# A change to a kernel

A Trainium2 kernel in raw Bass. Each change is traced through the code before it is run; then its result is given, and at the end why.

## The inputs

The reference program's inputs, by name, type and shape:

~~~text
x: float32 [1024, 768]
src: int32 [16384]
dst: int32 [16384]
L0_gnn_W1: float32 [768, 6144]
L0_gnn_a_src1: float32 [8, 768]
L0_gnn_a_dst1: float32 [8, 768]
L0_gnn_b1: float32 [6144]
L0_gnn_W2: float32 [6144, 768]
L0_gnn_a_src2: float32 [1, 768]
L0_gnn_a_dst2: float32 [1, 768]
L0_gnn_b2: float32 [768]
L1_gnn_W: float32 [768, 768]
L1_gnn_b: float32 [768]
~~~

## The kernel

This version passes the check below. Parts that the changes do not touch are left out, as marked.

~~~python
from contextlib import ExitStack
import concourse.bass as bass
from concourse import mybir
P = 128
F32 = mybir.dt.float32
F32R = mybir.dt.float32r
F16 = mybir.dt.float16
BF16 = mybir.dt.bfloat16
I32 = mybir.dt.int32
U8 = mybir.dt.uint8
U16 = mybir.dt.uint16
ALU = mybir.AluOpType
ACT = mybir.ActivationFunctionType
SLOPE = 0.2
EPS_DEN = 1e-16
EPS_LN = 1e-5
FAR = -1e38
XS = 1024.0
DIGIT = 4096
START = 16
def f32(ap):
    return ap.bitcast(F32)
# ... lines 23 to 27 left out
def network(nc, env):
# ... lines 29 to 32 left out
    N, D = x.shape
    E = src.shape[0]
    H = a_s1.shape[0]
    NT, KT = N // P, D // P
    HALF = N // 2
    DT = HALF // P
    CH = E // P
    CG = DIGIT // P
    NG = CH // CG
    RING = 8
    S = START
    assert CH == CG * NG and 2 * KT * H == CG * (NG - 1) and NT == 8 and KT == 6 and CG == 32
    with ExitStack() as ctx:
        def sb(name, shape, dt):
            return ctx.enter_context(nc.sbuf_tensor(name, shape, dt))
        sem = Sems(nc, ctx)
        ps = ctx.enter_context(nc.psum_tensor("ps", [P, 8, 512], F32))
# ... lines 50 to 55 stand in the diff
        work = sb("work", [P, 6, HALF], F32)
        a2 = sb("a2_rows", [P, 2, D], F32)
        xh = sb("xh", [P, NT, D], F16)
        xl = sb("xl", [P, NT, D], F16)
# ... lines 60 to 65 left out
        ones16 = sb("ones16", [P, P], F16)
# ... lines 67 to 70 left out
        b1u = sb("b1u", [P, 2, 8], F32)
        ta = sb("ta", [P, 2, HALF], F32)
        tb = sb("tb", [P, 2, HALF], F32)
# ... lines 74 to 76 left out
        rden = sb("rden", [P, HALF], F32)
        psum_high = sb("p_sums_high", [P, HALF], F32R)
        psum_low = sb("p_sums_low", [P, HALF], F32R)
        zt, ut, et = (work[:, 2 * i:2 * i + 2, :] for i in range(3))
        with ExitStack() as counting:
# ... lines 82 to 87 left out
            src_hot = early("src_hot", [P, RING, N], F16)
            iota = early("iota", [P, N], F16)
            wv = early("wv", [P, KT, D], F32)
            arow = early("arow", [P, 2, 2, D], F32)
            dst_hot = early("dst_hot", [P, RING, HALF], F16)
        ph, pl = [], []
        for i in range(2):
# ... lines 95 to 110 stand in the diff
        with ExitStack() as early_tail:
            def over(name, shape, dt):
                return early_tail.enter_context(nc.sbuf_tensor(name, shape, dt))
            over("pad_e0", [P, FIRST_TENANT + 54592], U8)
            hraw = over("h2_first_half", [P, DT, D], F32)
            over("pad_e1", [P, 12288], U8)
            mask2 = [over(f"mask2_{n}", [P, NT, HALF], BF16) for n in ("second", "first")][::-1]
        with ExitStack() as tail:
            def over(name, shape, dt):
                return tail.enter_context(nc.sbuf_tensor(name, shape, dt))
            over("pad_t0", [P, FIRST_TENANT], U8)
            h2h = [over("h2_high0", [P, DT, D + 2], F32R)]
            h2l = [over("h2_low0", [P, DT, D + 2], F32R)]
            over("pad_t1", [P, 3328], U8)
# ... lines 125 to 146 left out
        with ExitStack() as last_tail:
# ... lines 148 to 159 left out
            over("pad_g3", [P, 6208], U8)
            wgr = over("wg_raw", [P, 2, D], F32)
        clo = ct[:].bitcast(F16)
        def flat(ap):
            letters = "abcd"[:len(ap.shape) - 1]
            return ap.rearrange(f"p {' '.join(letters)} -> p ({' '.join(letters)})") if len(letters) > 1 else ap
        near = digits[:].bitcast(BF16)
        square = as_row[:].bitcast(BF16).rearrange("p (r n) -> p r n", n=HALF)
        lrow = flat(psums[:])[0:2 * H, :]
        edge_f = flat(ta[:])[:, 0:7 * CH].rearrange("p (c e) -> p c e", e=CH)
        edge_i = rden[:].bitcast(I32)[:, 0:2 * CH].rearrange("p (c e) -> p c e", e=CH)
        dst_low = rden[:].bitcast(I32)[:, 2 * CH:3 * CH]
        stat = flat(tb[:])[:, 0:9 * NT].rearrange("p (c t) -> p c t", t=NT)
# ... lines 173 to 178 stand in the diff
            return xT_front[:, k, :] if k < 4 else xT_back[:, k - 4, :]
        s_edges = sem("edges_loaded")
        s_x = sem("x_loaded")
        s_b1 = sem("b1_loaded")
        s_w = [sem(f"w_tile_loaded{k}") for k in range(KT)]
        s_a = [sem(f"a_rows_loaded{i}") for i in range(2)]
        s_const = sem("constants_made")
# ... lines 186 to 193 left out
        s_low = sem("low_digits")
# ... lines 195 to 212 left out
        s_addhi = sem("second_half_counts_added")
        s_near2 = sem("second_half_near_made")
# ... lines 215 to 220 stand in the diff
        m_rows = sem("logit_rows_stored")
        m_mask = sem("mask_half_loaded")
        m_a2 = sem("a2_rows_loaded")
# ... lines 224 to 247 left out
        m_zl = sem("z_low_done")
        m_w1 = [sem(f"w1_loaded{i}") for i in range(2)]
        m_w2 = [sem(f"w2_loaded{i}") for i in range(2)]
        m_w1h, m_w1l = sem("w1_high_done"), sem("w1_low_done")
        m_w2h, m_w2l = sem("w2_high_done"), sem("w2_low_done")
# ... lines 253 to 257 left out
        m_hh = sem("h_high_done")
        m_hl = sem("h_low_done")
        m_o = sem("h2_added")
        m_keep = sem("h2_half_copied")
# ... lines 262 to 275 left out
        t_raw = sem("h2_second_half_kept")
# ... lines 277 to 318 left out
        W2v = W2.rearrange("(c p) d -> p c d", p=P)
# ... lines 320 to 325 left out
        def counter(eng, u0):
            cache = {}
            def at(j, per, n):
                if isinstance(u0, int):
                    return (u0 + j) * per + n + S
                if per not in cache:
                    cache[per] = eng.snap(u0 * per)
                return cache[per] + (j * per + n + S)
            return at
# ... lines 335 to 414 left out
        def sync_tail(sp):
            sp.wait_ge(m_a2, 32)
# ... lines 417 to 445 left out
        def sp_pair(sp, u0):
            at = counter(sp, u0)
            for j in range(2):
                u = reg(sp, u0 + j)
                w1_at, w2_at, p_at, sum_at, last, max_at, spread_at = plan(u)
                if isinstance(u, int) and u == 0:
                    sp.wait_ge(m_top, DT + S)
                    sp.dma_start(as_row[:], logit_rows[1:2, :].to_broadcast([P, N])).then_inc(m_as, 16)
# ... lines 454 to 467 left out
                for t in range(last + 1):
# ... lines 469 to 475 left out
                        spread_sources(sp)
# ... lines 477 to 482 stand in the diff
            sp.dma_start(edge_i[:, 1, :], dst.rearrange("(p c) -> p c", p=P)).then_inc(s_edges, 16)
            for h in range(H):
                if h >= 2:
                    sp.wait_ge(s_v, 2 * KT * (h - 1))
                for sd, a in enumerate((a_s1, a_d1)):
                    sp.dma_start(arow[:, h % 2, sd, :], a[h:h + 1, :].to_broadcast([P, D])).then_inc(s_a[h % 2], 16)
# ... lines 489 to 494 stand in the diff
                sp.sem_inc(s, S)
            for s in m_abr:
# ... lines 497 to 512 stand in the diff
            for half in range(2):
# ... lines 514 to 517 left out
                if half == 0:
                    sp.wait_ge(m_keep, 6 + S)
                    sp.sem_inc(m_sp, 1)
                    sp.dma_start(h2_dram, work[:]).then_inc(m_store, 16)
# ... lines 522 to 524 left out
        def _(pool):
            pool.memset(half_col, 0.5 - 0.75 / DIGIT).then_inc(s_const, 1)
            pool.iota(iota[:], pattern=[[1, N]], base=0, channel_multiplier=0,
                      allow_small_or_imprecise_dtypes=True).then_inc(s_const, 1)
            pool.memset(ident[:], 0.0).then_inc(s_const, 1)
            pool.wait_ge(s_const, 3)
            pool.affine_select(out=ident[:], in_=ident[:], compare_op=ALU.not_equal, fill=1.0, base=0,
# ... lines 532 to 537 stand in the diff
            dve.wait_ge(s_high, NT * g + b + 1)
            if g == 0:
# ... lines 540 to 544 left out
            dve.scalar_tensor_tensor(out=out, in0=high, scalar=float(DIGIT), in1=ps[:, b, :], op0=ALU.mult,
                                     op1=ALU.add).then_inc(s_low, 1)
        def add_counts(dve, g, b, part):
            dve.wait_ge(s_low, NT * g + b + 1)
            if g >= 2:
                dve.wait_ge(s_add, NT * (g - 2) + b + 1)
            return dve.tensor_tensor(ct[:, b, part], ct[:, b, part], digits[:, b, part], ALU.add)
        def add_second_half(dve, b):
            dve.wait_ge(s_high, NT * (NG - 1) + b + 1)
            add_counts(dve, NG - 1, b, slice(HALF, N)).then_inc(s_addhi, 1)
        def averages(dve, n):
            if n == 0:
                dve.wait_ge(s_xsum, NT)
                dve.tensor_scalar(stat[:, 1, :], stat[:, 0, :], -1.0 / D, None, ALU.mult).then_inc(s_stat, 1)
# ... lines 559 to 577 left out
        def w_sum(dve, q):
# ... lines 579 to 582 left out
            if sd == 0:
                dve.wait_ge(s_w[k], 16 * (h + 1))
            if q >= 2:
                dve.wait_ge(s_v, q - 1)
            dve.tensor_tensor_reduce(v_junk[:, q % 2, :], wv[:, k, :], arow[:, h % 2, sd, :], 1.0, 0.0, ALU.mult,
                                     ALU.add, V[:, k, sd * H + h:sd * H + h + 1]).then_inc(s_v, 1)
        def count_edges(dve):
# ... lines 590 to 593 left out
            dve.tensor_scalar(edge_i[:, 0, :], edge_i[:, 1, :], HALF.bit_length() - 1, None,
                              ALU.logical_shift_right).then_inc(s_prep, 1)
            dve.wait_ge(s_prep, 3)
            dve.tensor_copy(edge_f[:, 1, :], dst_low).then_inc(s_prep, 1)
            dve.tensor_scalar(edge_f[:, 2, :], edge_i[:, 0, :], -float(DIGIT + 1), 1.0, ALU.mult,
                              ALU.add).then_inc(s_prep, 1)
            dve.wait_ge(s_const, 2)
            dve.wait_ge(s_prep, 5)
            def one_hots(c):
                slots_free(dve, c)
                if by_act(c):
                    dve.tensor_scalar(src_hot[:, c % RING, :], iota[:], edge_f[:, 0, c:c + 1], edge_f[:, 6, c:c + 1],
                                      ALU.is_equal, ALU.mult).then_inc(s_src, 1)
                else:
                    dve.tensor_scalar(src_hot[:, c % RING, :], iota[:], edge_f[:, 0, c:c + 1], None,
                                      ALU.is_equal).then_inc(s_src, 1)
                    dve.tensor_scalar(dst_hot[:, c % RING, :], iota[:, 0:HALF], edge_f[:, 1, c:c + 1],
                                      edge_f[:, 2, c:c + 1], ALU.is_equal, ALU.mult).then_inc(s_dst_v, 1)
# ... lines 612 to 659 left out
        def maxima_ab(dve, v, par):
# ... lines 661 to 670 left out
            dve.scalar_tensor_tensor(out=ab[par][:, 1, :], in0=ad, scalar=SLOPE, in1=top[:, 2, :],
                                     op0=ALU.mult, op1=ALU.subtract).then_inc(m_ab, 1)
# ... lines 673 to 683 left out
        def exponent_terms(dve, at, j, s, par, hv, first=False):
# ... lines 685 to 709 left out
        def exponent(dve, at, j, s, first=False, negated=False):
# ... lines 711 to 713 left out
        def weights(dve, at, j, s, tv, first=False):
            dve.wait_ge(m_exp, at(j, NT, s + 1))
            dve.tensor_tensor(slot(tb, s, first), slot(ta, s, first), ct[:, s, bass.ds(tv, HALF)],
                              ALU.mult).then_inc(m_p, 1)
        def weights_summed(dve, at, j, s, par):
# ... lines 719 to 727 left out
            dve.tensor_tensor(psums[:, par, :], before, tb[:, s % 2, :], ALU.add).then_inc(m_sum, 1)
        def weights_low(dve, at, j, s, par, first=False):
            dve.wait_ge(m_ph, at(j, NT, s + 1))
            dve.tensor_tensor(pl[par][:, s, :], slot(tb, s, first), ph[par][:, s, :], ALU.subtract)\
                .then_inc(m_pl, 1)
        def sum_low(dve, at, j, par):
            dve.wait_ge(m_sumhigh, at(j, 1, 1))
            dve.wait_ge(m_den, at(j, 1, 0))
            dve.tensor_tensor(psum_low[:], psums[:, par, :], f32(psum_high[:]), ALU.subtract)\
                .then_inc(m_sumlow, 1)
        def z_scaled(dve, at, j, k, source):
            dve.wait_ge(m_z, at(j, KT, k + 1))
            if k < 2:
                dve.wait_ge(m_zl, at(j, KT, 0))
                dve.wait_ge(m_rden, at(j, 1, 1))
            else:
                dve.wait_ge(m_zl, at(j, KT, k - 1))
# ... lines 745 to 759 stand in the diff
            dve.tensor_scalar(et[:, i % 2, :], ut[:, i % 2, :], 0.0, None, ALU.min).then_inc(m_neg, 1)
        def h_elu(dve, at, j, i):
            dve.wait_ge(m_eexp, at(j, KT, i + 1))
            dve.scalar_tensor_tensor(out=et[:, i % 2, :], in0=et[:, i % 2, :], scalar=-1.0, in1=ut[:, i % 2, :],
# ... lines 764 to 770 stand in the diff
            dve.wait_ge(m_as, 16 + S)
            for t in range(DT):
# ... lines 773 to 780 stand in the diff
                    exponent(dve, at, 0, s, first=True)
                if 1 <= s <= NT:
# ... lines 783 to 786 left out
                if s in (3, 5, 7, 9):
                    if s == 3:
                        dve.wait_ge(m_as, 32 + S)
                        dve.wait_ge(m_mkept, DT)
# ... lines 791 to 796 stand in the diff
                u = reg(dve, u0 + j)
                first = isinstance(u, int) and u == 0
# ... lines 799 to 803 left out
                for t in range(last + 1):
# ... lines 805 to 808 left out
                    if first and t == KT:
                        z_scaled(dve, at, j, 0, ps[:, 0, :])
                        exponent(dve, at, 1, 0, negated=True)
                        for n in range(KT):
                            if n + 1 < KT:
                                z_scaled(dve, at, j, n + 1, ps[:, n + 1, :])
                            z_low(dve, at, j, n)
                            if n == 0:
                                weights(dve, at, 1, 0, tv)
# ... lines 818 to 824 stand in the diff
                        dve.wait_ge(m_u, at(j, KT, -KT))
                        dve.tensor_copy(b1u[:, j, 0:KT], b1c[:, bass.ds(reg(dve, reg(dve, (u0 + j) % H) * KT), KT)])\
                            .then_inc(m_b1, 1)
                    if 0 <= k < KT and not first:
                        if k == 0:
                            dve.wait_ge(m_store, reg(dve, u // H) * 16 + S)
                        z_scaled(dve, at, j, k, bank[(k + 1) % 2])
                    if 0 <= i < KT:
                        h_negative(dve, at, j, i)
                    if t in w1_at and s is None:
                        w1_low(dve, at, j, w1_at[t])
# ... lines 836 to 868 left out
        def reduction(dve, kind, t):
# ... lines 870 to 872 left out
            if kind in ("as", "ad"):
                sd = ("as", "ad").index(kind)
                values = (hraw[:].rearrange("p t d -> p (t d)") if t < DT else flat(work[:]))
                dve.tensor_tensor_reduce(junk2[:, q % 2, :], values[:, t % DT * D:(t % DT + 1) * D], a2[:, sd, :], 1.0,
                                         0.0, ALU.mult, ALU.add, lc2[:, sd, t:t + 1]).then_inc(t_red, 1)
            else:
                n = ("first", "second").index(kind)
                row = ps[:, 5, :] if n == 1 and t < DT else asx[:]
                dve.tensor_tensor_reduce(junk2[:, q % 2, 0:HALF], mask2[n][:, t, :], row, 1.0, FAR,
                                         ALU.add, ALU.max, small2[:, n, t:t + 1]).then_inc(t_red, 1)
        def source_columns(dve, hf):
            c = slice(hf * DT, (hf + 1) * DT)
            dve.wait_ge(t_red, reduced("as", hf * DT + DT - 1))
            dve.tensor_scalar(lc2[:, 2, c], lc2[:, 0, c], -SLOPE, None, ALU.mult).then_inc(t_col, 1)
            dve.tensor_scalar(lc2[:, 3, c], lc2[:, 0, c], -1.0, None, ALU.mult).then_inc(t_col, 1)
        def score_maxima(dve, hf):
# ... lines 889 to 892 left out
            dve.tensor_tensor(small2[:, 3, c], small2[:, 2, c], lc2[:, 1, c], ALU.add).then_inc(t_small, 1)
            dve.wait_ge(t_small, 5 * hf + 2)
            dve.scalar_tensor_tensor(out=small2[:, 2, c], in0=small2[:, 3, c], scalar=SLOPE, in1=small2[:, 3, c],
                                     op0=ALU.mult, op1=ALU.max).then_inc(t_small, 1)
            dve.wait_ge(t_small, 5 * hf + 3)
            dve.scalar_tensor_tensor(out=ab2[hf][:, 1, :], in0=lc2[:, 1, c], scalar=SLOPE, in1=small2[:, 2, c],
                                     op0=ALU.mult, op1=ALU.subtract).then_inc(t_small, 1)
# ... lines 900 to 958 left out
        def x1_made(dve, t):
# ... lines 960 to 967 left out
            part = xt2[:, t, :].rearrange("p (b c) -> p b c", b=2)
# ... lines 969 to 1007 left out
        def vector_tail(dve):
# ... lines 1009 to 1060 left out
            dve.tensor_scalar(dinv[:, 0, :], root[:, 5, NT:2 * NT], XS, None, ALU.mult).then_inc(t_rs, 1)
            dve.tensor_scalar(dinv[:, 1, :], root[:, 5, NT:2 * NT], 1.0 / XS, None, ALU.mult).then_inc(t_rs, 1)
# ... lines 1063 to 1089 left out
            for t in range(NT):
                dve.tensor_tensor(xt2[:, t, :], xt2[:, t, :], b2row[:], ALU.add).then_inc(g_xb, 1)
            for k in range(KT):
                dve.wait_ge(g_wh, k + 1)
                dve.tensor_tensor(wgl[:, k, :], wgr[:, k % 2, :], f32(wgh[:, k, :]), ALU.subtract).then_inc(g_wl, 1)
            for n in range(2 * KT):
                hf, k = divmod(n, KT)
                dve.wait_ge(g_zh, n + 1)
                dve.tensor_tensor(z3l[:, k, hf * HALF:(hf + 1) * HALF], ps[:, k if hf == 0 else 6 + k % 2, :],
                                  f32(z3h[:, k, hf * HALF:(hf + 1) * HALF]), ALU.subtract).then_inc(g_zl, 1)
            for t in range(NT - 1):
                dve.wait_ge(g_o, t + 1)
                dve.wait_ge(g_xb, t + 1)
                part = xt2[:, t, :].rearrange("p (b c) -> p b c", b=2)
                dve.scalar_tensor_tensor(out=part, in0=ps[:, 2 * (t % 3):2 * (t % 3) + 2, 0:384],
                                         scalar=dinv[:, 1, t:t + 1], in1=part, op0=ALU.mult,
                                         op1=ALU.add).then_inc(g_y, 1)
            t = NT - 1
            for c in range(2):
                dve.wait_ge(g_o, t + c + 1)
                dve.wait_ge(g_xb, NT)
                part = xt2[:, t, c * 384:(c + 1) * 384]
                dve.scalar_tensor_tensor(out=part, in0=ps[:, 2 * (t % 3) + c, 0:384], scalar=dinv[:, 1, t:t + 1],
                                         in1=part, op0=ALU.mult, op1=ALU.add).then_inc(g_y, 1)
        @block.vector
        def _(dve):
            for s in (m_top, m_small, m_ab, m_terms, m_expo, m_p, m_pl, m_deneps, m_rden, m_zt, m_zl, m_w1l,
                      m_w2l, m_neg, m_elu, m_hl, m_keep, m_b1):
# ... lines 1118 to 1122 left out
            for half in range(2):
# ... lines 1124 to 1126 left out
                    dve_pair(dve, u0)
                if half == 0:
# ... lines 1129 to 1135 stand in the diff
            act.wait_ge(s_bank, NT * g + b + 1)
            if g >= 2:
                act.wait_ge(s_add, NT * (g - 2) + b + 1)
            out = ct[:, b, HALF:N] if g == 0 else digits[:, b, HALF:N]
            act.activation(out, ps[:, b, :], ACT.Relu, scale=-1.0 / DIGIT, bias=half_col).then_inc(s_high, 1)
        def square_of(act, n, c):
            if n >= 2:
                act.wait_ge(s_dst_a, n - 1)
            act.activation(square[:, n % 2, :], iota[:, 0:HALF], ACT.Square, bias=edge_f[:, 3, c:c + 1])\
                .then_inc(s_sq, 1)
        def target_hot(act, n, c):
            act.wait_ge(s_sq, n + 1)
# ... lines 1148 to 1154 stand in the diff
            for i, c in enumerate(chunks):
# ... lines 1156 to 1173 stand in the diff
                    act.activation(xt[:, n, :], xt[:, n, :], ACT.Identity, bias=stat[:, 1, n:n + 1]).then_inc(s_xc, 1)
                if n >= 1:
                    act.wait_ge(s_xc, n)
                    act.activation(xh[:, n - 1, :].bitcast(BF16), xt[:, n - 1, :], ACT.Square,
# ... lines 1178 to 1185 stand in the diff
                    act.activation(xt[:, n, :], xt[:, n, :], ACT.Relu, scale=stat[:, 8, n:n + 1]).then_inc(s_xr, 1)
# ... lines 1187 to 1198 stand in the diff
            for nh in range(2):
# ... lines 1200 to 1210 stand in the diff
            act.activation(lc02[:].rearrange("p t c -> p (t c)"), columns, ACT.Copy, scale=SLOPE).then_inc(s_lc, 1)
            act.activation(b1c[:], ps[:, 6, P:P + H * KT], ACT.Copy).then_inc(s_lc, 1)
            act.wait_ge(s_lc, 3)
            for n, scale in enumerate((-1.0, -SLOPE)):
                act.activation(lcn[:, n, :], lc[:, :, 1:2].rearrange("p t o -> p (t o)"), ACT.Copy, scale=scale)\
                    .then_inc(s_lc, 1)
            act.activation(rden[:, HALF - 1:HALF], ident[:, 0:1], ACT.Exp)
        def second_terms(act, s):
            at = counter(act, 1)
            if s >= 2:
                act.wait_ge(m_p, at(0, NT, s - 1))
            act.activation(ta[:, s % 2, :], ab_rows[1][:, 0, :], ACT.Relu, scale=-1.0, bias=lcn[:, 0, s:s + 1])
# ... lines 1223 to 1227 left out
        def exponential(act, at, j, s, first=False, negated=False):
# ... lines 1229 to 1231 left out
        def weights_high(act, at, j, s, par, first=False):
# ... lines 1233 to 1235 left out
            act.activation(ph[par][:, s, :], slot(tb, s, first), ACT.Copy).then_inc(m_ph, 1)
        def sum_high(act, at, j, par):
            act.wait_ge(m_sum, at(j, NT - 1, NT - 1))
            act.wait_ge(m_den, at(j, 1, 0))
            act.activation(psum_high[:], psums[:, par, :], ACT.Copy).then_inc(m_sumhigh, 1)
        def z_high(act, at, j, k):
            act.wait_ge(m_zt, at(j, KT, k + 1))
            if k == 0:
                act.wait_ge(m_h, at(j, KT, 0))
            act.activation(zh[:, k, :], zt[:, k % 2, :], ACT.Copy).then_inc(m_zh, 1)
# ... lines 1246 to 1262 stand in the diff
            act.activation(et[:, i % 2, :], et[:, i % 2, :], ACT.Exp).then_inc(m_eexp, 1)
        def h_high(act, at, j, i, first):
            act.wait_ge(m_elu, at(j, KT, i + 1))
# ... lines 1266 to 1272 stand in the diff
                act.wait_ge(m_top, t + 1 + S)
                act.activation(mask[:, t, :], ps[:, t, :].bitcast(BF16), ACT.Copy).then_inc(m_mkept, 1)
            act.wait_ge(m_terms, 1 + S)
            for a in range(2):
                act.activation(ab_rows[0][:, a, :], bank[1 - a], ACT.Copy).then_inc(m_fkept, 1)
            for s in range(NT + 2):
                if s < NT:
                    exponential(act, at, 0, s, first=True)
                if 1 <= s <= NT:
                    weights_high(act, at, 0, s - 1, 0, first=True)
# ... lines 1283 to 1288 stand in the diff
            def keep_second_mask(t):
                act.wait_ge(s_mp2, t + 1)
                act.activation(mask1[:, t, :], bank[1].bitcast(BF16), ACT.Copy, scale=-FAR, bias=FAR)\
# ... lines 1292 to 1297 left out
            z_high(act, at, 0, 0)
            keep_second_mask(1)
            exponential(act, at, 1, 0, negated=True)
            z_high(act, at, 0, 1)
# ... lines 1302 to 1339 left out
        def h2_high(act, t):
            hf, r = divmod(t, DT)
            values = flat(hraw[:]) if hf == 0 else flat(work[:])
            act.activation(h2h[hf][:, r, 0:D], values[:, r * D:(r + 1) * D], ACT.Copy).then_inc(t_hh, 1)
        def h2_extra(act, hf):
            one = ones16[:, 0:2].unsqueeze(1).to_broadcast([P, DT, 2])
            act.activation(h2h[hf][:, :, D:D + 2], one, ACT.Copy).then_inc(t_fix, 1)
            act.activation(h2l[hf][:, :, D:D + 2], one, ACT.Copy, scale=0.0).then_inc(t_fix, 1)
# ... lines 1348 to 1362 left out
        def negated_terms(act, n):
            hf, s = divmod(n, NT)
            if n == 0:
                act.wait_ge(t_abp, 1)
                act.wait_ge(t_col, 4)
                act.activation(tb2[:, 0, :], ps[:, 6, :], ACT.Relu, scale=-1.0, bias=lc2[:, 2, 0:1])                    .then_inc(t_tb, 1)
# ... lines 1369 to 1376 left out
            act.activation(tb2[:, n % 2, :], abr[hf][:, 1, :], ACT.Relu, scale=-1.0, bias=lc2[:, 2, s:s + 1])                .then_inc(t_tb, 1)
            act.activation(ta2[:, n % 2, :], abr[hf][:, 0, :], ACT.Relu, scale=-1.0, bias=lc2[:, 3, s:s + 1])                .then_inc(t_tb, 1)
        def counts_high(act, s):
# ... lines 1380 to 1384 left out
            act.activation(chi[s // DT][:, s % DT, :], ct[:, s, :], ACT.Copy).then_inc(t_ch, 1)
# ... lines 1386 to 1390 left out
        def scalar_tail(act):
            for b in range(6):
                act.wait_ge(t_bank, b + 1)
# ... lines 1394 to 1400 stand in the diff
            h2_extra(act, 1)
            act.wait_ge(t_row, 1)
            act.wait_ge(t_red, reduced("second", DT - 1))
            act.activation(asx[:], ps[:, 5, :], ACT.Copy).then_inc(t_rowk, 1)
            negated_terms(act, 0)
            act.activation(abr[0][:, 1, :], ps[:, 6, :], ACT.Copy).then_inc(t_abk, 1)
            for n in range(2 * NT):
                hf, s = divmod(n, NT)
                act.wait_ge(t_expo, n + 1)
                act.activation(ta2[:, n % 2, :], ta2[:, n % 2, :], ACT.Exp, scale=1.0 if n == 0 else -1.0)                    .then_inc(t_exp, 1)
                if n == 0:
                    act.activation(abr[0][:, 0, :], ps[:, 7, :], ACT.Copy).then_inc(t_abk, 1)
# ... lines 1413 to 1415 left out
                act.activation(p2h[hf][:, s, :], tb2[:, n % 2, :], ACT.Copy).then_inc(t_ph, 1)
# ... lines 1417 to 1433 left out
            for k in range(KT):
                act.wait_ge(g_w[k % 2], 16 * (k // 2 + 1))
                act.activation(wgh[:, k, :], wgr[:, k % 2, :], ACT.Copy).then_inc(g_wh, 1)
# ... lines 1437 to 1442 left out
        def _(act):
            act.wait_ge(s_edges, 32)
            act.dma_start(xt[:], x.rearrange("(t p) d -> p t d", p=P)).then_inc(s_x, 16)
            for s in (m_exp, m_ph, m_zh, m_w1h, m_w2h, m_u, m_eexp, m_hh):
# ... lines 1447 to 1450 left out
            for half in range(2):
# ... lines 1452 to 1455 left out
                if half == 0:
# ... lines 1457 to 1463 stand in the diff
            pe.wait_ge(s_src, c + 1)
# ... lines 1465 to 1467 left out
        def turn_x(pe, units):
            for i in units:
                k, nh = i // 2, i % 2
                pe.wait_ge(s_low, NT * (1 + i // 6) + i % 6 + 1)
# ... lines 1472 to 1474 left out
        def logits(pe):
            pe.wait_ge(s_v, 2 * KT * H)
            pe.wait_ge(s_low, NT * 3)
# ... lines 1478 to 1484 left out
        def count_products(pe, g):
            last = 4 if g < NG - 1 else RING
            steps = [(0, 1), *((j,) for j in range(2, CG - last)), tuple(range(CG - last, CG))]
            for step in steps:
                for b in range(NT):
                    if step[0] == 0 and g >= 1:
                        pe.wait_ge(s_low, NT * (g - 1) + b + 1)
# ... lines 1492 to 1505 left out
        def to_row(pe, out, columns):
            for t in range(DT):
                mm = pe.matmul(out[:, t * P:(t + 1) * P], columns[:, t:t + 1].to_broadcast([P, P]), ident[:],
# ... lines 1509 to 1517 left out
        def keep_warm_first(pe, products):
            pe.wait_ge(s_low, NT * NG)
            for n in range(products):
                pe.matmul(ps[:, 5, :], xh[:, 0, 0:P], xh[:, n % NT, 0:512], start=True, stop=True)
# ... lines 1522 to 1527 stand in the diff
                             ident[0:2 * H, 0:2 * H])
            pe.wait_ge(s_b1, 16)
            pe.transpose(ps[:, 6, P:P + H * KT], b1r, ident[0:H * KT, 0:H * KT]).then_inc(s_lcp, 1)
# ... lines 1531 to 1533 left out
            to_row(pe, bank[1], ab[0][:, 0, :])
            pe.wait_ge(s_lc, 3)
            to_row(pe, bank[0], ab[0][:, 1, :])
            keep_warm_first(pe, 14)
        def first_z(pe):
            def part(s, k, terms, start, stop):
# ... lines 1540 to 1595 left out
        def h_tile(pe, at, j, i, first=False):
            pe.wait_ge(m_w1l, at(j, KT, i + 1))
# ... lines 1598 to 1613 left out
        def h2_tile(pe, at, j, i, opens=False):
# ... lines 1615 to 1791 left out
            convolution(pe)
        @block.tensor
# ... lines 1794 to 1800 stand in the diff
                    turn_x(pe, range(0, 6))
# ... lines 1802 to 1806 left out
            for half in range(2):
# ... lines 1808 to 1810 left out
                if half == 0:
                    h2_tile(pe, counter(pe, H - 1), 0, KT - 1)
            pe_pair(pe, END, 1)
            tensor_tail(pe)
def build(nc, x, src, dst, W1, a_s1, a_d1, b1, W2, a_s2, a_d2, b2, Wg, bg, out):
    N, D = x.shape
    H = a_s1.shape[0]
    NT, KT, HALF = N // P, D // P, N // 2
    env = dict(x=x, src=src, dst=dst, W1=W1, a_s1=a_s1, a_d1=a_d1, b1=b1, W2=W2, a_s2=a_s2, a_d2=a_d2,
               b2=b2, Wg=Wg, bg=bg, out=out)
    for name, shape, dt in (("logit_rows", (H, N), F32), ("mask_dram", (2, P, NT // 2, N), BF16),
                            ("ab_dram", (2, 2, HALF), F32), ("as_dram", (HALF,), F32), ("h2_dram", (P, 6, 512), F32)):
        env[name] = nc.dram_tensor(name, shape, dt).ap()
# ... lines 1824 to 1841 left out
~~~

## The check

Each version is built for the chip and then run in the instruction-level simulator with its race detector on. The run must end, and the outputs must be finite and agree with the reference within bounds. A version can fail by a data race, a semaphore race, a deadlock, NaN or inf, wrong values, a read of memory that it has not written, or a refusal by the build. The simulator fills memory that was never written with NaN and refuses most reads of bytes that still belong to an earlier tile.

## Change 1, to the kernel above

~~~diff
--- before.py
+++ after.py
@@ -50,6 +50,7 @@
         h2ps = ps[:, 0:6, :]
         bank = [ps[:, 6, :], ps[:, 7, :]]
         ct = sb("ct", [P, NT, N], U16)
+        scale = sb("scales", [P, 8], F32)
         heads = ExitStack()
         def sb(name, shape, dt):
             return heads.enter_context(nc.sbuf_tensor(name, shape, dt))
@@ -95,16 +96,24 @@
             ph.append(sb(f"p_high{i}", [P, NT, HALF], F16))
             pl.append(sb(f"p_low{i}", [P, NT, HALF], F16))
         mask = sb("mask_half", [P, DT, N], BF16)
-        zh = sb("z_high", [P, KT, HALF], F32R)
-        zl = sb("z_low", [P, KT, HALF], F32R)
+        zh = sb("z_high", [P, KT, HALF], F16)
+        sb("pad_z_high", [P, 2 * KT * HALF], U8)
+        zl = sb("z_low", [P, KT, HALF], F16)
+        sb("pad_z_low", [P, 2 * KT * HALF], U8)
         w1r = sb("w1_raw", [P, 2, KT, P], F32)
-        w1h = sb("w1_high", [P, 2, KT, P], F32R)
-        w1l = sb("w1_low", [P, 2, KT, P], F32R)
+        w1h = sb("w1_high", [P, 2, KT, P], F16)
+        sb("pad_w1_high", [P, 2 * 2 * D], U8)
+        w1l = sb("w1_low", [P, 2, KT, P], F16)
+        sb("pad_w1_low", [P, 2 * 2 * D], U8)
         w2r = sb("w2_raw", [P, 2, D], F32)
-        w2h = sb("w2_high", [P, 2, D], F32R)
-        w2l = sb("w2_low", [P, 2, D], F32R)
-        hh = sb("h_high", [P, 3, HALF], F32R)
-        hl = sb("h_low", [P, 3, HALF], F32R)
+        w2h = sb("w2_high", [P, 2, D], F16)
+        sb("pad_w2_high", [P, 2 * 2 * D], U8)
+        w2l = sb("w2_low", [P, 2, D], F16)
+        sb("pad_w2_low", [P, 2 * 2 * D], U8)
+        hh = sb("h_high", [P, 3, HALF], F16)
+        sb("pad_h_high", [P, 2 * 3 * HALF], U8)
+        hl = sb("h_low", [P, 3, HALF], F16)
+        sb("pad_h_low", [P, 2 * 3 * HALF], U8)
         ab_rows = [sb(f"ab_rows{i}", [P, 2, HALF], F32) for i in range(2)]
         heads.close()
         FIRST_TENANT = 4 * (6 * HALF + 2 * D)
@@ -173,6 +182,15 @@
         b1r = flat(tb[:])[0:H * KT, 128:128 + P]
         ones_raw = flat(tb[:])[:, 384:384 + P]
         half_col = flat(tb[:])[:, 512:513]
+        square_sums = flat(tb[:])[:, 528:528 + 4 * KT * 2].rearrange("p (w n) -> p w n", w=2)
+        norms = flat(tb[:])[:, 600:602]
+        exponent_bits = [flat(tb[:]).bitcast(I32)[:, 604 + 2 * n:606 + 2 * n] for n in range(4)]
+        square_junk = flat(a2[:]).bitcast(BF16)
+        W1_SCALE, W2_SCALE, H_SCALE, H_BACK, H2_BACK = (scale[:, n:n + 1] for n in range(5))
+        def w2_stage(r):
+            if r < 2:
+                return work[:].rearrange("p b c -> p (b c)")[:, 2 * r * D:2 * (r + 1) * D].rearrange("p (c d) -> p c d", d=D)
+            return wv[:, 2 * r - 2:2 * r, :]
         v_junk = junk[:, 0:2, 0:D]
         mask1 = flat(arow[:]).bitcast(BF16)[:, 0:DT * N].rearrange("p (t n) -> p t n", n=N)
         def xT(k):
@@ -215,6 +233,9 @@
         s_mp2 = sem("second_half_mask_turned")
         s_mk2 = sem("second_half_mask_kept")
         s_mst = sem("masks_stored")
+        s_fsq = sem("weight_squares_summed")
+        s_total = sem("square_totals_ready")
+        s_scale = sem("scale_steps")
         m_first = sem("first_rows_ready")
         m_fkept = sem("first_rows_kept")
         m_mkept = sem("first_mask_kept")
@@ -477,6 +498,10 @@
                     if last_head(u) and t == last:
                         sp.wait_ge(m_z, (END + 2) * KT + S)
                         load_masks(sp, 1)
+        def stage_w2(sp, n):
+            if n >= 4:
+                sp.wait_ge(s_fsq, 2 * H + 1 + n - 3)
+            sp.dma_start(w2_stage(n % 4), W2v[:, 2 * n:2 * n + 2, :]).then_inc(s_w[n % 4], 16)
         @block.sync
         def _(sp):
             sp.dma_start(edge_i[:, 0, :], src.rearrange("(p c) -> p c", p=P)).then_inc(s_edges, 16)
@@ -489,6 +514,7 @@
                 for k in range(KT):
                     if h >= 1:
                         sp.wait_ge(s_v, 2 * KT * (h - 1) + 2 * (k + 1))
+                        sp.wait_ge(s_fsq, 2 * (h - 1) + k // 3 + 1)
                     sp.dma_start(wv[:, k, :], W1n[:, k, h, :]).then_inc(s_w[k], 16)
             sp.dma_start(b1r, env["b1"].rearrange("(c p) -> c p", p=P)).then_inc(s_b1, 16)
             for s in (*m_w1, *m_w2, m_store, m_as):
@@ -497,16 +523,26 @@
                 sp.sem_inc(s, 16 + S)
             for s in (m_mask, m_abs):
                 sp.sem_inc(s, 32 + S)
+            for n in range(2):
+                stage_w2(sp, n)
             sp.wait_ge(s_v, 2 * KT * H)
+            sp.wait_ge(s_fsq, 2 * H)
+            for n in range(2, 4):
+                stage_w2(sp, n)
             for i in range(2):
                 sp.dma_start(w2r[:, i, :], W2v[:, i, :]).then_inc(m_w2[i], 16)
-            sp.dma_start(a2[:, 0, :], env["a_s2"].to_broadcast([P, D])).then_inc(m_a2, 16)
-            sp.dma_start(a2[:, 1, :], env["a_d2"].to_broadcast([P, D])).then_inc(m_a2, 16)
+            for n in range(4, 8):
+                stage_w2(sp, n)
             sp.wait_ge(s_lr, 2)
             sp.dma_start(logit_rows, lrow[0:H, :]).then_inc(m_rows, 16)
             sp.wait_ge(m_rows, 16)
             sp.wait_ge(s_dst_a, made_by(CH - 1, True))
             sp.dma_start(as_row[:], logit_rows[0:1, :].to_broadcast([P, N])).then_inc(m_as, 16)
+            for n in range(8, 4 * KT):
+                stage_w2(sp, n)
+            sp.wait_ge(s_fsq, 2 * H + 1 + 4 * KT)
+            sp.dma_start(a2[:, 0, :], env["a_s2"].to_broadcast([P, D])).then_inc(m_a2, 16)
+            sp.dma_start(a2[:, 1, :], env["a_d2"].to_broadcast([P, D])).then_inc(m_a2, 16)
             sp.wait_ge(s_bank, NT * NG)
             for i in range(2):
                 sp.dma_start(w1r[:, i, :, :], W1v[:, :, i, :]).then_inc(m_w1[i], 16)
@@ -532,6 +568,7 @@
                                pattern=[[-1, P]], channel_multiplier=1).then_inc(s_const, 1)
             pool.wait_ge(s_const, 4)
             pool.tensor_copy(ident_b[:], ident[:]).then_inc(s_const, 1)
+            pool.memset(square_sums, 0.0).then_inc(s_const, 1)
             pool.memset(ones_raw, 1.0).then_inc(s_const, 1)
             pool.memset(ones16[:], 1.0).then_inc(s_const, 1)
         def low_digit(dve, g, b):
@@ -745,15 +782,15 @@
             dve.tensor_tensor(zt[:, k % 2, :], source, rden[:], ALU.mult).then_inc(m_zt, 1)
         def z_low(dve, at, j, k):
             dve.wait_ge(m_zh, at(j, KT, k + 1))
-            dve.tensor_tensor(zl[:, k, :], zt[:, k % 2, :], f32(zh[:, k, :]), ALU.subtract).then_inc(m_zl, 1)
+            dve.tensor_tensor(zl[:, k, :], zt[:, k % 2, :], zh[:, k, :], ALU.subtract).then_inc(m_zl, 1)
         def w1_low(dve, at, j, i):
             dve.wait_ge(m_w1h, at(j, KT, i + 1))
-            dve.tensor_tensor(w1l[:, i % 2, :, :], w1r[:, i % 2, :, :], f32(w1h[:, i % 2, :, :]),
-                              ALU.subtract).then_inc(m_w1l, 1)
+            dve.scalar_tensor_tensor(out=w1l[:, i % 2, :, :], in0=w1r[:, i % 2, :, :], scalar=W1_SCALE,
+                                     in1=w1h[:, i % 2, :, :], op0=ALU.mult, op1=ALU.subtract).then_inc(m_w1l, 1)
         def w2_low(dve, at, j, i):
             dve.wait_ge(m_w2h, at(j, KT, i + 1))
-            dve.tensor_tensor(w2l[:, i % 2, :], w2r[:, i % 2, :], f32(w2h[:, i % 2, :]),
-                              ALU.subtract).then_inc(m_w2l, 1)
+            dve.scalar_tensor_tensor(out=w2l[:, i % 2, :], in0=w2r[:, i % 2, :], scalar=W2_SCALE,
+                                     in1=w2h[:, i % 2, :], op0=ALU.mult, op1=ALU.subtract).then_inc(m_w2l, 1)
         def h_negative(dve, at, j, i):
             dve.wait_ge(m_u, at(j, KT, i + 1))
             dve.wait_ge(m_hl, at(j, KT, i - 1))
@@ -764,7 +801,27 @@
                                      op0=ALU.add, op1=ALU.max).then_inc(m_elu, 1)
         def h_low(dve, at, j, i):
             dve.wait_ge(m_hh, at(j, KT, i + 1))
-            dve.tensor_tensor(hl[:, i % 3, :], et[:, i % 2, :], f32(hh[:, i % 3, :]), ALU.subtract).then_inc(m_hl, 1)
+            dve.scalar_tensor_tensor(out=hl[:, i % 3, :], in0=et[:, i % 2, :], scalar=H_SCALE, in1=hh[:, i % 3, :],
+                                     op0=ALU.mult, op1=ALU.subtract).then_inc(m_hl, 1)
+        def power_scales(dve):
+            one = float(1 << 23)
+            bits, e, back, both = exponent_bits
+            dve.wait_ge(s_total, 1)
+            dve.tensor_reduce(norms, ps[:, 4, 0:8 * KT].rearrange("p (w n) -> p w n", w=2), mybir.AxisListType.X,
+                              ALU.add).then_inc(s_scale, 1)
+            dve.wait_ge(s_scale, 1)
+            dve.tensor_scalar(bits, norms.bitcast(I32), 23, None, ALU.logical_shift_right).then_inc(s_scale, 1)
+            dve.wait_ge(s_scale, 2)
+            dve.tensor_scalar(back, bits, 1.0, 48.0, ALU.add, ALU.max).then_inc(s_scale, 1)
+            dve.wait_ge(s_scale, 3)
+            dve.tensor_scalar(e, back, 1, None, ALU.logical_shift_right).then_inc(s_scale, 1)
+            dve.wait_ge(s_scale, 4)
+            dve.tensor_scalar(scale[:, 0:2].bitcast(I32), e, -one, 204 * one, ALU.mult, ALU.add)
+            dve.tensor_scalar(H_SCALE.bitcast(I32), e[:, 0:1], -one, 200 * one, ALU.mult, ALU.add)
+            dve.tensor_scalar(H_BACK.bitcast(I32), e[:, 0:1], one, 40 * one, ALU.mult, ALU.add)
+            dve.tensor_tensor(both[:, 0:1], e[:, 0:1], e[:, 1:2], ALU.add).then_inc(s_scale, 1)
+            dve.wait_ge(s_scale, 5)
+            dve.tensor_scalar(H2_BACK.bitcast(I32), both[:, 0:1], one, -23 * one, ALU.mult, ALU.add).then_inc(s_scale, 1)
         def first_weights(dve):
             at = counter(dve, 0)
             dve.wait_ge(s_mp, 1)
@@ -773,8 +830,7 @@
                 maximum(dve, 0, t, ps[:, t, :].bitcast(BF16), as_row[:])
             dve.wait_ge(s_lc, 3)
             maxima_ab(dve, 0, 0)
-            for i in range(2):
-                w1_low(dve, at, 0, i)
+            power_scales(dve)
             for s in range(NT + 2):
                 if s < NT:
                     exponent_terms(dve, at, 0, s, 0, 0, first=True)
@@ -791,6 +847,9 @@
                         dve.wait_ge(m_ab, 1 + S)
                     maximum(dve, 1, (s - 3) // 2, mask[:, (s - 3) // 2, :], as_row[:])
             maxima_ab(dve, 1, 1)
+            dve.wait_ge(s_scale, 6)
+            for i in range(2):
+                w1_low(dve, at, 0, i)
         def dve_pair(dve, u0):
             at = counter(dve, u0)
             for j in range(2):
@@ -818,7 +877,7 @@
                     if t == 0:
                         dve.wait_ge(m_den, at(j, 1, 1))
                         dve.wait_ge(m_zt, at(j, KT, 0))
-                        dve.tensor_scalar(rden[:], bank[0], EPS_DEN, XS, ALU.add, ALU.mult)\
+                        dve.tensor_scalar(rden[:], bank[0], EPS_DEN, None, ALU.add)\
                             .then_inc(m_deneps, 1)
                         dve.wait_ge(m_deneps, at(j, 1, 1))
                         dve.reciprocal(rden[:], rden[:]).then_inc(m_rden, 1)
@@ -1129,7 +1188,7 @@
                     dve.wait_ge(m_o, H * KT + S)
                     dve.wait_ge(m_hl, H * KT + S)
                     for b in range(3, 6):
-                        dve.tensor_copy(work[:, b, :], h2ps[:, b, :]).then_inc(m_keep, 1)
+                        dve.tensor_scalar(work[:, b, :], h2ps[:, b, :], H2_BACK, None, ALU.mult).then_inc(m_keep, 1)
             dve_pair(dve, END)
             vector_tail(dve)
         def high_digit(act, g, b):
@@ -1148,7 +1207,25 @@
             slots_free(act, c)
             act.activation(dst_hot[:, c % RING, :], square[:, n % 2, :], ACT.Relu, scale=edge_f[:, 5, c:c + 1],
                            bias=edge_f[:, 4, c:c + 1]).then_inc(s_dst_a, 1)
-        def scalar_hots(act, g):
+        def squares_w1(act, n):
+            h, part = divmod(n, 2)
+            for k in range(3 * part, 3 * part + 3):
+                act.wait_ge(s_w[k], 16 * (h + 1))
+            if n >= 1:
+                act.wait_ge(s_fsq, n)
+            act.activation(square_junk[:, 0:3 * D], wv[:, 3 * part:3 * part + 3, :].rearrange("p k d -> p (k d)"),
+                           ACT.Square, accum_out=square_sums[:, 0, n:n + 1]).then_inc(s_fsq, 1)
+        def squares_b1(act):
+            act.wait_ge(s_b1, 16)
+            act.wait_ge(s_fsq, 2 * H)
+            act.activation(square_junk[0:H * KT, 0:P], b1r, ACT.Square, scale=D ** -0.5,
+                           accum_out=square_sums[0:H * KT, 0, 2 * H:2 * H + 1]).then_inc(s_fsq, 1)
+        def squares_w2(act, n):
+            act.wait_ge(s_w[n % 4], 16 * (H + n // 4 + 1))
+            act.wait_ge(s_fsq, 2 * H + 1 + n)
+            act.activation(square_junk[:, 0:2 * D], w2_stage(n % 4).rearrange("p c d -> p (c d)"), ACT.Square,
+                           accum_out=square_sums[:, 1, n:n + 1]).then_inc(s_fsq, 1)
+        def scalar_hots(act, g, squares):
             chunks = [c for c in range(g * CG, (g + 1) * CG) if by_act(c)]
             n0 = made_by(g * CG - 1, True)
             square_of(act, n0, chunks[0])
@@ -1156,18 +1233,23 @@
                 if i + 1 < len(chunks):
                     square_of(act, n0 + i + 1, chunks[i + 1])
                 target_hot(act, n0 + i, c)
+                if i in squares:
+                    squares_w1(act, squares[i])
         def keep_turned_x(act, units):
             for i in units:
                 k, nh = i // 2, i % 2
                 act.wait_ge(s_xTp, i + 1)
                 act.activation(xT(k)[:, nh * 512:(nh + 1) * 512], ps[:, i % 6, :], ACT.Copy).then_inc(s_xT, 1)
         def count_scalar(act):
-            act.wait_ge(s_const, 7)
+            act.wait_ge(s_const, 8)
             act.activation(ones[:], ones_raw, ACT.Copy).then_inc(s_const, 1)
+            squares_w1(act, 0)
+            squares_w1(act, 1)
             act.wait_ge(s_x, 16)
             for t in range(NT):
                 act.activation(xh[:, t, :].bitcast(BF16), xt[:, t, :], ACT.Copy, accum_out=stat[:, 0, t:t + 1])\
                     .then_inc(s_xsum, 1)
+            squares_w1(act, 2)
             act.wait_ge(s_stat, 1)
             for n in range(NT + 1):
                 if n < NT:
@@ -1178,8 +1260,11 @@
                                    accum_out=stat[:, 2, n - 1:n]).then_inc(s_xsq, 1)
             act.wait_ge(s_stat, 2)
             act.activation(stat[:, 4, :], stat[:, 3, :], ACT.Sqrt).then_inc(s_root, 1)
+            squares_w1(act, 3)
+            squares_w1(act, 4)
             for b in range(NT):
                 high_digit(act, 0, b)
+            squares_w1(act, 5)
             act.wait_ge(s_stat, 7)
             for n in range(NT + 1):
                 if n < NT:
@@ -1187,12 +1272,18 @@
                 if n >= 1:
                     act.wait_ge(s_xr, n)
                     act.activation(xh[:, n - 1, :], xt[:, n - 1, :], ACT.Copy).then_inc(s_xhi, 1)
+                if n in (4, NT):
+                    squares_w1(act, 6 + n // NT)
             act.wait_ge(s_prep, 9)
-            scalar_hots(act, 1)
+            scalar_hots(act, 1, {4: 8, 10: 9, 16: 10})
             for b in range(NT):
                 high_digit(act, 1, b)
+            squares_w1(act, 11)
             keep_turned_x(act, range(0, 6))
-            scalar_hots(act, 2)
+            scalar_hots(act, 2, {3: 12, 8: 13, 14: 14, 20: 15})
+            squares_b1(act)
+            for n in range(4):
+                squares_w2(act, n)
             for b in range(NT):
                 high_digit(act, 2, b)
             keep_turned_x(act, range(6, 12))
@@ -1200,11 +1291,10 @@
                 act.wait_ge(s_lrp, nh + 1)
                 act.activation(lrow[:, nh * 512:(nh + 1) * 512], ps[0:2 * H, 6 + nh, :], ACT.Copy, scale=1.0 / XS)\
                     .then_inc(s_lr, 1)
+            for n in range(4, 4 * KT):
+                squares_w2(act, n)
             for b in range(NT):
                 high_digit(act, 3, b)
-            at = counter(act, 0)
-            for i in range(2):
-                w1_high(act, at, 0, i)
             act.wait_ge(s_lcp, 1)
             columns = ps[:, 6, 0:NT * 2 * H]
             act.activation(lc[:].rearrange("p t c -> p (t c)"), columns, ACT.Copy).then_inc(s_lc, 1)
@@ -1246,17 +1336,18 @@
         def w1_high(act, at, j, i):
             act.wait_ge(m_w1[i % 2], at(j, 8 * KT, 16 * (i // 2 + 1)))
             act.wait_ge(m_h, at(j, KT, i - 1))
-            act.activation(w1h[:, i % 2, :, :], w1r[:, i % 2, :, :], ACT.Copy).then_inc(m_w1h, 1)
+            act.activation(w1h[:, i % 2, :, :], w1r[:, i % 2, :, :], ACT.Identity, scale=W1_SCALE).then_inc(m_w1h, 1)
         def w2_high(act, at, j, i):
             act.wait_ge(m_w2[i % 2], at(j, 8 * KT, 16 * (i // 2 + 1)))
             act.wait_ge(m_o, at(j, KT, i - 1))
-            act.activation(w2h[:, i % 2, :], w2r[:, i % 2, :], ACT.Copy).then_inc(m_w2h, 1)
+            act.activation(w2h[:, i % 2, :], w2r[:, i % 2, :], ACT.Identity, scale=W2_SCALE).then_inc(m_w2h, 1)
         def h_biased(act, at, j, i):
             act.wait_ge(m_h, at(j, KT, i + 1))
             if i == 0:
                 act.wait_ge(m_b1, at(j, 1, 1))
             act.wait_ge(m_elu, at(j, KT, i - 1))
-            act.activation(ut[:, i % 2, :], bank[(i + 1) % 2], ACT.Identity, bias=b1u[:, j, i:i + 1])\
+            act.activation(ut[:, i % 2, :], bank[(i + 1) % 2], ACT.Identity, scale=H_BACK,
+                           bias=b1u[:, j, i:i + 1])\
                 .then_inc(m_u, 1)
         def h_exp(act, at, j, i):
             act.wait_ge(m_neg, at(j, KT, i + 1))
@@ -1266,7 +1357,7 @@
             if first and i == 0:
                 act.wait_ge(s_mst, 32)
             act.wait_ge(m_o, at(j, KT, i - 2))
-            act.activation(hh[:, i % 3, :], et[:, i % 2, :], ACT.Copy).then_inc(m_hh, 1)
+            act.activation(hh[:, i % 3, :], et[:, i % 2, :], ACT.Identity, scale=H_SCALE).then_inc(m_hh, 1)
         def first_scalar(act):
             at = counter(act, 0)
             for t in range(DT):
@@ -1283,6 +1374,9 @@
                 if s >= 2:
                     act.wait_ge(s_addhi, s - 1)
                     act.activation(near[:, s - 2, HALF:N], ct[:, s - 2, HALF:N], ACT.Sign).then_inc(s_near2, 1)
+            act.wait_ge(s_scale, 6)
+            for i in range(2):
+                w1_high(act, at, 0, i)
             for a in range(2):
                 act.wait_ge(m_first, a + 3)
                 act.activation(ab_rows[1][:, a, :], bank[1], ACT.Copy).then_inc(m_fkept, 1)
@@ -1394,7 +1488,7 @@
                 if b == 0:
                     act.wait_ge(m_zl, (END + 2) * KT + S)
                     act.wait_ge(m_hl, (END + 2) * KT + S)
-                act.activation(work[:, b, :], h2ps[:, b, :], ACT.Copy).then_inc(t_raw, 1)
+                act.activation(work[:, b, :], h2ps[:, b, :], ACT.Identity, scale=H2_BACK).then_inc(t_raw, 1)
             act.wait_ge(t_raw, 6)
             for t in range(DT, NT):
                 h2_high(act, t)
@@ -1457,7 +1551,7 @@
                     act.wait_ge(m_o, H * KT + S)
                     act.wait_ge(m_hl, H * KT + S)
                     for b in range(3):
-                        act.activation(work[:, b, :], h2ps[:, b, :], ACT.Copy).then_inc(m_keep, 1)
+                        act.activation(work[:, b, :], h2ps[:, b, :], ACT.Identity, scale=H2_BACK).then_inc(m_keep, 1)
             act_pair(act, END)
             scalar_tail(act)
         def hots_ready(pe, c):
@@ -1522,6 +1616,11 @@
         def first_rows(pe):
             for s in range(NT):
                 turn_near(pe, s)
+                if s == DT - 1:
+                    pe.wait_ge(s_low, NT * (NG - 1) + 5)
+                    pe.wait_ge(s_fsq, 2 * H + 1 + 4 * KT)
+                    pe.matmul(ps[:, 4, 0:8 * KT], ones_raw, square_sums.rearrange("p w n -> p (w n)"), start=True,
+                              stop=True).then_inc(s_total, 1)
             pe.wait_ge(s_low, NT * (NG - 1) + 7)
             for t in range(NT):
                 pe.transpose(ps[:, 6, t * 2 * H:(t + 1) * 2 * H], lrow[:, t * P:(t + 1) * P],
@@ -1794,7 +1893,7 @@
         def _(pe):
             for s in (m_den, m_z, m_h, m_o):
                 pe.sem_inc(s, S)
-            pe.wait_ge(s_const, 8)
+            pe.wait_ge(s_const, 9)
             for g in range(NG):
                 if g == 2:
                     pe.wait_ge(s_xr, NT)
~~~

### Trace

1. The diff, in order:
   - `scale` [P,8] F32 is added before `heads`.
   - z, w1, w2 and h high/low go from F32R to F16, each with a pad.
   - Aliases in `tb`: `square_sums`, `norms`, `exponent_bits`. `square_junk` lies over `a2`. `w2_stage` lies over `work` and `wv`.
   - Semaphores `s_fsq`, `s_total` and `s_scale` are added.
   - `stage_w2` is added, using `s_w[n % 4]`. The `wv` reload gains an `s_fsq` wait, and the W2 stages and the a2 loads are reordered.
   - Pool gains a memset, so the constants count rises to 8 and 9.
   - DVE: low parts take scales, `power_scales` is added, `w1_low` moves, and `rden` loses XS.
   - ACT: `squares_w1`, `squares_b1` and `squares_w2` are added, high parts are scaled, and `w1_high` moves.
   - PE: one matmul into bank 4 is added.

2. Sizes. `zh` took 6·512·4 = 12288 bytes; it now takes 6144 plus a pad of 6144. `w1h` has 1536 elements: 3072 + 3072. `w2h` is the same. `hh`: 3072 + 3072. The layout under `FIRST_TENANT` therefore keeps its distances, and everything after `ct` moves by 32 bytes. `square_junk` has 3072 bf16 elements and the largest write is 3·768 = 2304.

3. The aliases in `tb`. `stat` ends at 72, `b1r` covers 128:256, `ones_raw` 384:512, and `half_col` is 512. `square_sums` covers 528:576, `norms` 600:602, and the bits 604:612. No overlap. From `2 * KT * H == CG * (NG - 1)` and the indices in use, H = 8 and NG = 4. `squares_w1` fills columns 0..15, b1 fills 16, and `squares_w2` fills 24 columns. Unwritten columns are zeroed by the Pool memset before `s_const` reaches 8.

4. Constants. Pool gives half_col 1, iota 2, ident 3, select 4, ident_b 5, square_sums 6, ones_raw 7, ones16 8. ACT waits for 8 and makes 9; PE waits for 9. The counts agree.

5. Values. Let e be the halved exponent, so the norm is below 2^(e-63). W1_SCALE is 2^(77-e), which keeps weights below 2^14 and inside F16. z carries 1024 because XS left `rden`; the layer-norm bound √768·1024 is about 28400, which fits. The h PSUM holds h·2^(87-e), and H_BACK is 2^(e-87). H_SCALE is 2^(73-e). The h2 product carries 2^(150-e1-e2), and H2_BACK has field e1+e2-23, which is its inverse. The immediates are small multiples of 2^23, exact in fp32, and 204·2^23 is below 2^31. Wrong scaling is excluded.

6. Bank 4. Could the new matmul meet a reader? `pe.wait_ge(s_low, NT * (NG - 1) + 5)` waits for 29, the low digit of bank 4 in the last group. DVE reads the totals before it makes any first weight, and `first_z` consumes those weights. The lines of `first_z` are left out, but this dependency appears sufficient.

7. Deadlock between ACT squares and DVE sums. The bound 96 = 32·3 and `logits` point to one sum per chunk in groups 0..2; the loop itself is left out. First: `squares_w1(2)` needs head 1, k 0..2, so `s_v` ≥ 6 and `s_fsq` ≥ 1. Middle: n = 8 at i = 4 needs head 4, so `s_v` ≥ 42. Chunk 41 needs chunk 33's slot, and five ACT chunks in group 1 reach at least chunk 36. Last: n = 15 at i = 20 needs `s_v` ≥ 84. Chunk 83 needs slot 75, and 21 ACT chunks reach at least 84. No cycle appears. That `by_act` gives at least 21 chunks in group 2 is on a line left out.

8. W2 stage order. `stage_w2(2)` and (3) write `wv` after `s_v` ≥ 96 and `s_fsq` ≥ 16, so every reader is done. Stage n ≥ 4 waits for 17+n-3, meaning square n-4 is done. The a2 rows are loaded after 41, the last use of `square_junk`. Buffer reuse is closed here. Does anything live in `work` when stages 0 and 1 arrive? The printed users `zt`, `ut` and `et` come later.

9. The semaphores of stages 0 and 1. Both use `s_w[0]` and `s_w[1]`, which the head loads also use. The last load on `s_w[0]` is head 7, k = 0, issued once `s_v` ≥ 74 and `s_fsq` ≥ 13. It takes the semaphore from 112 to 128. Its waiters are `dve.wait_ge(s_w[k], 16 * (h + 1))` for q = 84 and `act.wait_ge(s_w[k], 16 * (h + 1))` in `squares_w1(14)`, both at 128.

10. What does SP wait for before `for n in range(2): stage_w2(sp, n)`? Its strongest earlier waits are those of head 7, k = 5: `s_v` ≥ 72+12 = 84 and `s_fsq` ≥ 12+1+1 = 14. `s_v` = 84 covers q = 0..83, all heads up to 6. `s_fsq` = 14 covers n = 0..13, head 6 again. Neither implies that any head 7 load has landed. The b1 DMA and the `sem_inc` lines add no wait. The later `sp.wait_ge(s_v, 2 * KT * H)` stands after stages 0 and 1.

11. So the head 7 load of `wv[:, 0, :]` and stage 0's load into `work` can be in flight together, each adding 16 to `s_w[0]` from 112. The wait for 128 can be met by a mixture of the two loads' increments, while `wv[:, 0, :]` is still being written. `s_w[1]` has the same state. Does the shared SP queue order them? The Trainium skill's DMA page states that completion is not FIFO per issuing engine, and that two DMAs in flight sharing one semaphore can let a wait pass early. Nothing closes this.

12. Every earlier reuse was protected: head h, k waits for `s_v` past both sums of head h-1, k, and for the matching `s_fsq`. Stages 2 and 3 follow 96 and 16. Only stages 0 and 1, whose destination is free, lack the order on the count.

13. Remaining places. DVE writes `scale` in three instructions without an increment, but the fourth increments to 5 and the next to 6 on the same FIFO engine; readers wait for 6. `w1_high` comes after `s_scale` ≥ 6 on ACT, and DVE's `w1_low` comes after its own maxima, so the first rows do not depend on it. The per-partition scale operands are legal [P,1] columns. The PE operands of `h_tile` are on lines left out; both sides changed to F16 together.

14. Weighing. Sizes, scales, bank 4 and slot waits hold on the printed lines. The fault met first is the unordered pair of DMA increments on `s_w[0]` (and `s_w[1]`) against the waits for 128. By usual timing the head 7 load lands long before stage 0, so values would probably be right, but a check of increment order against waits should report it. The forecast is a semaphore race around head 7; the chief uncertainty is whether the detector orders DMAs of one queue.

Verdict before the run: it fails with a semaphore race (chance of passing: 24 in 100).

### Result

The version failed with a semaphore race.

~~~text
SemaphoreRace: SP (I-219) increments semaphore 103:w_tile_loaded0 from 128 to 144 and is not ordered after Activation (I-5526)'s wait for it >= 128, which can be met by SP (I-192) (incremented it to 128) and also by this update: on hardware the wait may pass after either.
~~~

## Trying a fix

Steps 9 to 11 found it: I-219 is stage 0's load (128 to 144), I-192 head 7's, and I-5526 the wait in `squares_w1(14)`. Stage 1 repeats it on `s_w[1]`. Both must follow the DVE and ACT waits; the existing waits for 96 and 16 supply that.

~~~diff
--- before.py
+++ after.py
@@ -524,9 +524,7 @@
             for s in (m_mask, m_abs):
                 sp.sem_inc(s, 32 + S)
-            for n in range(2):
-                stage_w2(sp, n)
             sp.wait_ge(s_v, 2 * KT * H)
             sp.wait_ge(s_fsq, 2 * H)
-            for n in range(2, 4):
+            for n in range(4):
                 stage_w2(sp, n)
             for i in range(2):
~~~

`s_v` at 96 and `s_fsq` at 16 come after every wait for 128, so stages 0 and 1 can no longer meet one. Counts and buffers stay as they were. No new deadlock is expected: SP already waited here before stage 2, and `squares_w2` follows `squares_w1(15)` on ACT. Later stages wait for the square four stages back. A hidden fault in the scales or left-out lines remains the main risk. Chance of passing: 77 in 100.

The patched version deadlocked.

~~~text
DeadlockException: Deadlock detected!
simulate(): machine quiescent with 40 timeline(s) still parked — deadlock:
  core 0 I-14812: parked on SemWait { wait: SyncWait { sync_type: semaphore, id: 96, ant_name: Some("barrier_Pool_Activation_PE_DVE_SP_gather"), wait_mode: sem_ge_imm, wait_value: Some(4), wait_reg: None }, receive_overhead_ns: 8 }
  core 0 I-1722: parked on SemWait { wait: SyncWait { sync_type: semaphore, id: 119, ant_name: Some("high_digits"), wait_mode: sem_ge_imm, wait_value: Some(17), wait_reg: None }, receive_overhead_ns: 11 }
  core 0 I-220: parked on SemWait { wait: SyncWait { sync_type: semaphore, id: 122, ant_name: Some("w_a_summed"), wait_mode: sem_ge_imm, wait_value: Some(96), wait_reg: None }, receive_overhead_ns: 0 }
[cut]
~~~

### A second try, on top of the first

The race is gone, and the deadlock looks like a fault it hid. I-220 is SP's wait for `s_v` at 96, before any W2 stage. I-1722 waits for `s_high` at 17, which is `low_digit` with g = 2 and b = 0 on DVE, so some of the 96 sums likely follow that digit on a left-out line; the message is cut. ACT makes digit 17 in `high_digit(act, 2, 0)`, but change 1 put `squares_w2` for n = 0 to 3 in front. Those squares await stages that SP holds until 96, closing the ring. Before the first try, n = 2 and 3 closed the same ring. The squares must follow group 2's digits. After the `lrow` loop is the safe place: `logits` itself awaits 96, and the original reached it without these squares.

~~~diff
--- before.py
+++ after.py
@@ -1281,6 +1281,4 @@
             scalar_hots(act, 2, {3: 12, 8: 13, 14: 14, 20: 15})
             squares_b1(act)
-            for n in range(4):
-                squares_w2(act, n)
             for b in range(NT):
                 high_digit(act, 2, b)
@@ -1290,5 +1288,5 @@
                 act.activation(lrow[:, nh * 512:(nh + 1) * 512], ps[0:2 * H, 6 + nh, :], ACT.Copy, scale=1.0 / XS)\
                     .then_inc(s_lr, 1)
-            for n in range(4, 4 * KT):
+            for n in range(4 * KT):
                 squares_w2(act, n)
             for b in range(NT):
~~~

ACT now makes group 2's digits, the turned x and the `lrow` copies without any W2 stage, so DVE can finish its sums and SP can pass 96. The square order and the `s_fsq` counts are unchanged. SP's stages 4 to 7 wait for squares that come after `s_lr` on ACT, so that wait cannot close a ring. Overlays on left-out lines and later code not yet reached remain the risk. Chance of passing: 77 in 100.

The patched version passed the check.

The run confirms the two patches together; neither was run alone to a pass, and the patched version was not run on a chip. They cure both faults. Given up are the early loads of stages 0 and 1, which needed only to follow head 7's loads on the same semaphores, or the waits for them, and the squares between the group 2 hots and digits. The first try's "Both must follow the DVE and ACT waits" is too strict, since an order after head 7's completed loads would also do. That try looked only for a new deadlock and missed the ring that change 1 already held through stages 2 and 3. In the second try, the squares must not stand ahead of ACT work that the 96 sums still need, and the place after the `lrow` loop is one that meets this. That sums follow digit 17 is read from the two parked waits, because the lines that order them are left out; ACT's own parked wait is not in the printed part of the message.

## Why change 1 failed

The message points to the first rule: an update that can also meet a wait must be ordered after that wait, or after the updates that the wait counts. Before the change, only the head loads counted on `s_w`, each behind the previous head's sums. On a chip, the Trainium skill's page "DMA: Bandwidth & Descriptors" states that two DMAs in flight on one semaphore can fill each other's count before the data has landed, so sums or squares could read part of `wv[:, 0, :]` too early.

The second rule is that an engine must not wait for a load whose issuer waits for work that needs that engine's later output. Before the change, `high_digit(act, 2, b)` came directly after `scalar_hots(act, 2)`, with no load in between.

The trace in hindsight. Steps 9 to 11 decided the race, and the recount gives the same numbers. The first result settles step 14's doubt for this case: the increments of these two DMAs issued by SP on one semaphore are not taken as ordered by their queue. Its remark that values would probably be right is a timing guess, not run. The deadlock was missed: step 7 followed `squares_w1` only, and step 8 checked the W2 stages for buffer reuse, not for what ACT still owed DVE behind those squares. Step 7's "No cycle appears" therefore does not hold for all of ACT's squares, and it did not weigh that sums can stand behind DVE's wait for digit 17. Step 7 rested on left-out lines, `by_act` and the chunk loop, and step 6 partly on the body of `first_z`. The patched version keeps the scales, aliases and bank 4 product of steps 3 to 6, so those closings agree with a simulator pass.

To carry over. When further DMAs are put on a semaphore that earlier loads already use, check that each new DMA is ordered after every wait for the previous count, or after the loads that this count counts, even if the new destination is a free buffer. Then check that no engine waits for such a load ahead of work that the issuer's own wait depends on.
